# A change to a kernel

A Trainium2 kernel in raw Bass. Each change is traced through the code before it is run; then its result is given, and at the end why.

## The inputs

The reference program's inputs, by name, type and shape:

~~~text
L0_attn_a_x: float32 [4, 1024, 128]
L0_attn_a_Wqkv: float32 [384, 128]
L0_attn_a_bqkv: float32 [384]
L0_attn_a_Wo: float32 [128, 128]
L0_attn_a_bo: float32 [128]
L0_attn_b_W_in: float32 [2, 512, 128]
L0_attn_b_conv_w: float32 [2, 256, 4]
L0_attn_b_conv_b: float32 [2, 256]
L0_attn_b_W_x: float32 [2, 40, 256]
L0_attn_b_W_dt: float32 [2, 256, 8]
L0_attn_b_b_dt: float32 [2, 256]
L0_attn_b_A_log: float32 [2, 256, 16]
L0_attn_b_D: float32 [2, 256]
L0_attn_b_W_out: float32 [2, 128, 256]
L0_ffn_gate_weight: float32 [8, 128]
L0_ffn_shared_gate_up: float32 [1876, 128]
L0_ffn_shared_down: float32 [128, 938]
L0_ffn_experts_gate_up: float32 [8, 1876, 128]
L0_ffn_experts_down: float32 [8, 128, 938]
~~~

## The kernel

This version passes the check below. Parts that the changes do not touch are left out, as marked.

~~~python
from contextlib import ExitStack
import concourse.bass as bass
from concourse import mybir
import numpy as np
F32 = mybir.dt.float32
BF16 = mybir.dt.bfloat16
I32 = mybir.dt.int32
U32 = mybir.dt.uint32
ALU = mybir.AluOpType
ACT = mybir.ActivationFunctionType
AX = mybir.AxisListType
ds = bass.ds
P = 128
B, T, D = 4, 1024, 128
NT = B * T // P
# ... lines 16 to 23 left out
E, I = 8, 938
NC = -(-I // P)
# ... lines 26 to 29 left out
GU = 2 * FULL + TAIL
EXPERT = GU + NC * D
CA = 4
LODGERS = 8
SLOTS = 2 * NT + E - 1
UNROLL = 4
QUARTERS = 4
BATCH = 4
# ... lines 38 to 42 left out
NL, DI, NS, TAPS, RANK = 2, 256, 16, 4, 8
HALF = DI // P
# ... lines 45 to 50 stand in the diff
    eng.wait_ge(sem, value)
def hybrid_block_kernel(nc, a, out):
    ctx = ExitStack()
    with ctx:
# ... lines 55 to 58 left out
        X = sb("X", [P, NT * D])
        ident = sb("ident", [P, P])
        experts = sb("experts", [P, (E + 1) * EXPERT])
# ... lines 62 to 68 left out
        before = sb("before", [P, P])
# ... lines 70 to 87 left out
        def load_experts(sp):
            sp.dma_start(gateT[:], a["gateT"]).then_inc(experts_in, 16)
            for dst, name in shapes:
                sp.dma_start(dst[:], a[name]).then_inc(experts_in, 16)
            sp.dma_start(marks[:].rearrange("p k t -> p (k t)"), a["marks"]).then_inc(experts_in, 16)
# ... lines 93 to 98 stand in the diff
        spent = []
        spent_ffn = []
        shapes = [(ones_tile, "ones_tile"), (all_ones, "all_ones"), (before, "before"), (ahead, "ahead"),
                  (tile_number, "tile_number"), (tile_start, "tile_start"), (lane, "lane"), (spill, "spill")]
        EXPERTS_IN = 16 * (2 + len(shapes) + E + 1)
        def row_sums(dve, t):
# ... lines 105 to 114 stand in the diff
            dve.wait_ge(s_stats, nth * 2 - 1)
            dve.tensor_scalar(mu, mu, 0.5, None, ALU.mult)
            dve.tensor_scalar(var, var, 1.0 / D, EPS, ALU.mult, ALU.add)
            dve.scalar_tensor_tensor(gap, gap, 0.25, gap, ALU.mult, ALU.mult).then_inc(s_stats, 1)
            dve.wait_ge(s_stats, nth * 2)
            dve.tensor_tensor(var, var, gap, ALU.add).then_inc(s_var, 1)
        def inverses(dve, s_std, s_rstd, nth=1, of=whole):
            dve.wait_ge(s_std, nth)
            dve.reciprocal(of(rstd[:]), of(rstd[:])).then_inc(s_rstd, 1)
            dve.wait_ge(s_rstd, nth)
        def deviations(act, s_var, s_std, nth=1, of=whole):
            act.wait_ge(s_var, nth)
            act.activation(of(rstd[:]), of(rstd[:]), ACT.Sqrt).then_inc(s_std, 1)
        def layernorm(dve, dst, t):
            return dve.tensor_scalar(dst, X[:, ds(t * D, D)], mean[:, ds(t, 1)], rstd[:, ds(t, 1)], ALU.subtract, ALU.mult)
        def attention():
            scope = ExitStack()
            with scope:
                def tb(name, shape, dt=F32):
                    return sb(name, shape, dt, scope)
                def ts(name):
                    spent.append(sem("at_" + name, scope))
                    return spent[-1]
# ... lines 138 to 431 left out
        def ffn(n):
            scope = ExitStack()
            with scope:
                def tb(name, shape, dt=F32):
                    return sb(f"f{n}_" + name, shape, dt, scope)
                def ts(name):
                    made = sem(f"f{n}_" + name, scope)
                    if n == 0:
                        spent_ffn.append(made)
                    return made
# ... lines 442 to 457 left out
                with inner:
                    def tb(name, shape, dt=F32):
                        return sb(f"f{n}_" + name, shape, dt, inner)
# ... lines 461 to 500 left out
                    s_stats, s_var, s_std, s_rstd = ts("stats"), ts("var"), ts("std"), ts("rstd")
                    s_ln, s_turn, s_cols, s_logit = ts("ln"), ts("turn"), ts("cols"), ts("logit")
# ... lines 503 to 510 left out
                    GROUP = SEG // P
# ... lines 512 to 520 left out
                    def shared(chunk, end, groups, after=lambda g, c: None):
                        for k, g in enumerate(groups):
                            for c in range(NC):
# ... lines 524 to 529 stand in the diff
                            before(m)
                            for i in range(UNROLL):
                                body(m * UNROLL + i, i % 2, i)
# ... lines 533 to 538 left out
                    with nc.Block() as block:
                        @block.vector
                        def _(dve):
# ... lines 542 to 567 left out
                            def normalise():
                                dve.wait_ge(s_rexp, 1)
                                own(dve.tensor_reduce(red[:], probs, AX.X, ALU.add))
                                own(dve.reciprocal(red[:], red[:]))
                                own(dve.tensor_tensor(probs, probs, per_token(red[:]), ALU.mult))
# ... lines 573 to 691 left out
                            def combine(first, stop):
                                final = []
                                for j, g, w in SHARES[first:stop]:
# ... lines 695 to 697 left out
                                    ins = dve.scalar_tensor_tensor(X[:, j * D:(j + 1) * D], g[:, j, :], w[:, j:j + 1], X[:, j * D:(j + 1) * D],
# ... lines 699 to 702 left out
                                    row_sums(dve, j)
                            def beside_late(g, c):
# ... lines 705 to 710 stand in the diff
                                for j in range(NT - GROUP, NT):
                                    row_sums(dve, j)
                        @block.scalar
                        def _(act):
# ... lines 715 to 725 left out
                            def chunk(g, c, follows):
# ... lines 727 to 732 left out
                            def copy_out(g):
# ... lines 734 to 742 left out
                            def body(t, s, i):
                                if exists(t):
# ... lines 745 to 750 left out
                                    act.wait_ge(s_upB, t + 1)
                                    act.activation(gated[:, B_], GATE_B[:, 0:WB], ACT.Silu).then_inc(s_gB, 1)
# ... lines 753 to 759 stand in the diff
                            def turn(g):
                                wait(pe, s_cols, g - 1)
                                pe.wait_ge(s_ln, g + 1)
                                for i in range(GROUP):
                                    mm = pe.transpose((ta_ps, tb_ps)[g % 2][:, i * P:(i + 1) * P], rows[:, g * GROUP + i, :], ident[:])
                                mm.then_inc(s_turn, 1)
# ... lines 766 to 823 left out
                            def columns(where, rows, at, width):
                                return experts[0:rows, where + at:where + at + width] if isinstance(where, int) else experts[0:rows, ds(where + at, width)]
# ... lines 826 to 866 left out
                            if n:
                                pe.wait_ge(lodgers_in, 16 * LODGERS)
                            turn_in(0, 0)
                            pe.wait_ge(s_xS, GROUPS - LATE)
# ... lines 871 to 877 stand in the diff
                                for used in spent:
                                    sp.sem_clear(used)
# ... lines 880 to 886 left out
                            for q in range(2):
                                sp.wait_ge(s_home[q], (SLOTS + 1 - q) // 2 * 16)
                            for c in range(QUARTERS):
                                for q, g in enumerate((G0, G1)):
# ... lines 891 to 896 stand in the diff
                                    sp.wait_ge(s_sum, -(-2 * j.stop // COMBINED))
                                    if c == QUARTERS - 1:
                                        sp.wait_ge(s_xS, GROUPS)
                                    sp.dma_start(out.rearrange("(t p) d -> p t d", p=P)[:, j, :], X[:].rearrange("p (t d) -> p t d", d=D)[:, j, :]).then_inc(s_out, 16)
                                sp.wait_ge(s_out, 16 * QUARTERS)
                        @block.gpsimd
                        def _(pool):
# ... lines 904 to 934 left out
                            def turn(m):
                                found_tiles = UNROLL if not isinstance(m, int) or m < SLOTS // UNROLL else SLOTS % UNROLL
                                _, found = nc.values_load_multi_w_load_instructions(weights_at[0:1, ds(m, 1), 0:found_tiles], engines=[mybir.EngineType.Pool], min_val=0, max_val=(E - 1) * EXPERT)
                                for i, where in enumerate(found):
                                    t = m * UNROLL + i
                                    fetch(t, i % 2, where)
                                    if exists(t + 2):
                                        gather(t + 2, i % 2)
                                    if not isinstance(t, int) or t >= 2:
                                        home(t - 2, i % 2)
                            turn(0)
                            with pool.Fori(1, SLOTS // UNROLL) as m:
                                turn(m)
# ... lines 948 to 953 stand in the diff
                def tb(name, shape, dt=F32):
                    return sb("m_" + name, shape, dt, scope)
                def ts(name):
# ... lines 957 to 965 stand in the diff
                ACROSS_AT = {15: 2, 1: 5, 3: 8, 6: 11, 9: 14}
# ... lines 967 to 978 stand in the diff
                zu = tb("zu", [P, 2, 2 * HALF, SEG])
                parts = tb("parts", [3 * 32, 2, SEG], BF16)
                delta = tb("delta", [P, 2, HALF, SEG])
# ... lines 982 to 1004 stand in the diff
                rows_out = [nc.dram_tensor(f"m_rows_{k}", (2 * NS, SEG), F32, kind="Internal").ap() for k in range(2)]
                z = lambda U: zu[:, 1 - U % 2, 0:HALF, :]
                u = lambda U: zu[:, U % 2, HALF:2 * HALF, :]
                y = turned.rearrange("p (h t) -> p h t", h=HALF)
                ps = scope.enter_context(nc.psum_tensor("m_ps", [P, 8, SEG], F32))
                Y = ps[:, 0:HALF, :]
# ... lines 1011 to 1017 stand in the diff
                s_side0, s_side1, s_read0, s_read1 = ts("side0"), ts("side1"), ts("read0"), ts("read1")
                s_silu, s_rows, s_bc, s_rounded, s_less, s_parts = (ts(x) for x in ("silu", "rows", "bc", "rounded", "less", "parts"))
                s_soft, s_dt, s_dtu = ts("soft"), ts("dt"), ts("dtu")
                s_rows_out, s_b_rep, s_away, s_last, s_steps, s_shift = (ts(x) for x in ("rows_out", "b_rep", "away", "last", "steps", "shift"))
# ... lines 1022 to 1033 stand in the diff
                UNITS = lower[:LEAD] + [x for pair in zip(upper, lower[LEAD:]) for x in pair] + upper[len(lower) - LEAD:]
                N_UNITS = len(UNITS)
                STEPS = N_UNITS * NS
# ... lines 1037 to 1039 left out
                def columns_in(U, k):
                    l, s, t = UNITS[U]
                    at = PAD + t % C * SEG - HIST + k
                    return (xT if l == 0 else hT)[:, s, at:at + SEG]
# ... lines 1044 to 1052 stand in the diff
                    if V < N_UNITS:
                        uses0.append(("conv", V))
                        uses1.append(("conv", V))
# ... lines 1056 to 1065 left out
                nth0 = {use: k for k, use in enumerate(uses0)}
                nth1 = {use: k for k, use in enumerate(uses1)}
# ... lines 1068 to 1073 left out
                nth_away = {G: k for k, G in enumerate(G for G in range(STEPS) if G % NS in AWAY)}
                kept = [(U, n) for U in range(N_UNITS) if UNITS[U][2] % C < C - 1 for n in range(0, NS, 2)]
                nth_kept = {x: k for k, x in enumerate(kept)}
# ... lines 1077 to 1085 stand in the diff
                            sp.sem_clear(used)
                        for V in range(N_UNITS):
                            sp.wait_ge(s_bc, V + 1)
# ... lines 1089 to 1096 left out
                            for g in range(GROUPS):
                                Q = V * GROUPS + g
                                at = NS + g * C_GROUP
                                wait(sp, s_seen, (Q - C_RING + 1) * C_GROUP)
                                sp.dma_start(c_rep[:, Q % C_RING], rows_out[V % 2][at:at + C_GROUP, :].unsqueeze(0).to_broadcast([P, C_GROUP, SEG])).then_inc(s_c[Q % C_RING], 16)
                    @block.tensor
# ... lines 1103 to 1109 stand in the diff
                            mm.then_inc(s_side, 1)
                        def convolve(V, h, taps):
                            bank, s_side, s_read, nth = (SIDE0, s_side0, s_read0, nth0) if h == 0 else (SIDE1, s_side1, s_read1, nth1)
                            l = UNITS[V][0]
                            if taps[0] == 0:
# ... lines 1115 to 1118 left out
                                elif V:
# ... lines 1120 to 1122 left out
                                    else:
                                        pe.wait_ge(s_read1, nth1["turn", k] + 1)
                            for k in taps:
                                mm = pe.matmul(bank, conv_w[:, l, k, h * P:(h + 1) * P], columns_in(V, k), start=(k == 0), stop=(k == TAPS - 1))
                            if taps[-1] == TAPS - 1:
# ... lines 1128 to 1134 stand in the diff
                            for h in range(HALF):
                                mm = pe.matmul(SIDE1[0:XR], x_w[:, l * HALF + h, :], u(V)[:, h, :], start=(h == 0), stop=(h == HALF - 1))
# ... lines 1137 to 1145 left out
                        def gate(V, h):
                            bank, s_side, s_read, nth = (SIDE0, s_side0, s_read0, nth0) if h == 0 else (SIDE1, s_side1, s_read1, nth1)
# ... lines 1148 to 1219 left out
                        def project_out(W):
                            l = UNITS[W][0]
                            pe.wait_ge(s_y, W + 1)
                            if l < NL - 1:
                                for h in range(HALF):
                                    mm = pe.matmul(SIDE0, out_w[:, l * HALF + h, :], y[:, h, :], start=(h == 0), stop=(h == HALF - 1))
                            else:
                                for i in range(TILES):
# ... lines 1228 to 1237 stand in the diff
                        pe.wait_ge(s_w, WEIGHTS)
# ... lines 1239 to 1246 stand in the diff
                            rows_b(0, h)
                        for h in range(HALF):
# ... lines 1249 to 1255 stand in the diff
                            V, W = U + 1, U - 1
                            added = [m for m in ADDED[n] if m >= 0 or U]
# ... lines 1258 to 1299 left out
                    def _(act):
                        deviations(act, s_var, s_std)
                        def columns(k):
                            l, s, t = lower[k]
                            at = PAD + t % C * SEG
                            bank, s_side, s_read, nth = (SIDE0, s_side0, s_read0, nth0) if k < 2 else (SIDE1, s_side1, s_read1, nth1)
                            act.wait_ge(s_side, nth["turn", k] + 1)
                            act.activation(xT[:, s, at:at + SEG], bank, ACT.Copy).then_inc(s_read, 1)
                        def convolved(V, h):
                            bank, s_side, s_read, nth = (SIDE0, s_side0, s_read0, nth0) if h == 0 else (SIDE1, s_side1, s_read1, nth1)
                            lh = UNITS[V][0] * HALF + h
                            act.wait_ge(s_side, nth["conv", V] + 1)
                            act.activation(u(V)[:, h, :], bank, ACT.Identity, bias=conv_b[:, lh:lh + 1]).then_inc(s_read, 1)
# ... lines 1313 to 1319 stand in the diff
                            act.wait_ge(s_read0, nth0["gate", U] + 1)
                            act.wait_ge(s_read1, nth1["gate", U] + 1)
                            act.activation(z(U), z(U), ACT.Silu).then_inc(s_silu, 1)
                        def skipped(U):
# ... lines 1324 to 1330 stand in the diff
                        def round_high(V):
                            act.wait_ge(s_rows, V + 1)
                            wait(act, s_rows_out, 16 * V)
                            act.activation(bc[0:XR], SIDE1[0:XR], ACT.Copy).then_inc(s_bc, 1)
# ... lines 1335 to 1342 left out
                        def steps_in(V, h):
                            act.wait_ge(s_side0, nth0[f"dt{h}", V] + 1)
                            act.activation(delta[:, V % 2, h, :], SIDE0, ACT.Relu)
                            act.activation(delta_u[:, V % 2, h, :], SIDE0, ACT.Abs).then_inc(s_read0, 1)
# ... lines 1347 to 1353 stand in the diff
                            act.wait_ge(s_side, nth["gate", V] + 1)
                            act.activation(z(V)[:, h, :], bank, ACT.Copy).then_inc(s_read, 1)
# ... lines 1356 to 1376 left out
                        def scale(G):
# ... lines 1378 to 1382 left out
                            for i in range(TILES):
                                ins = act.activation(scaled[:, k % SCALED, i, :], across[:, i, :], ACT.Copy, scale=b_across[:, i * NS + n:i * NS + n + 1])
# ... lines 1385 to 1396 left out
                        def normalise(k):
                            l, s, t = lower[k]
                            act.wait_ge(s_added, k)
                            act.wait_ge(s_shift, 1)
                            for i in range(TILES):
                                j = tokens(s, t) + i
                                ins = act.activation(xn[:, i * P:(i + 1) * P], X[:, j * D:(j + 1) * D], ACT.Identity, scale=rstd[:, j:j + 1], bias=shift[:, j:j + 1])
                            ins.then_inc(s_ln, 1)
                        def keep(U, n):
# ... lines 1406 to 1427 stand in the diff
                        decays(1)
                        for h in range(HALF):
# ... lines 1430 to 1432 left out
                        scale(ACROSS[0])
                        for G in range(STEPS):
# ... lines 1435 to 1441 stand in the diff
                            if V < N_UNITS:
                                if n == Y_COPY:
                                    convolved(V, 0)
# ... lines 1445 to 1469 left out
                            if n == TURN and U + 2 < TURNS:
                                columns(U + 2)
                            if n in ACROSS_AT:
# ... lines 1473 to 1479 stand in the diff
                                    columns_b(V)
                                if n == DU_TURN:
                                    delta_u_across(V)
                            if n % 2 == 0 and ((U, n - 2) in nth_kept if n else (W, NS - 2) in nth_kept):
                                keep(*((U, n - 2) if n else (W, NS - 2)))
# ... lines 1485 to 1497 stand in the diff
                            pool.wait_ge(s_dtu, U + 1)
                            pool.wait_ge(s_b_rep, 16 * (U + 1))
                            wait(pool, s_state, (G - DECAYS + 1) * HALF)
                            pool.tensor_tensor(dA[:, n % DECAYS], delta_u[:, U % 2], b_rep[:, AWAY.index(n), :].unsqueeze(1).to_broadcast([P, HALF, SEG]), ALU.mult).then_inc(s_away, 1)
# ... lines 1502 to 1504 left out
                        for G in range(STEPS):
# ... lines 1506 to 1511 left out
                            pool.tensor_tensor(seen[:, n % SEEN], state[:, n % RING], c_rep[:, Q % C_RING, n % C_GROUP, :].unsqueeze(1).to_broadcast([P, HALF, SEG]), ALU.mult).then_inc(s_seen, 1)
                            V = U + 1
                            if n in AWAY_AT:
                                m = AWAY_AT[n] + (NS if AWAY_AT[n] < n else 0)
# ... lines 1516 to 1522 stand in the diff
                                pool.tensor_tensor(delta_u[:, V % 2], delta[:, V % 2], u(V), ALU.mult).then_inc(s_dtu, 1)
                            if n == TURN and U + 2 < TURNS:
                                add_input(U + 2)
                    @block.vector
                    def _(dve):
                        variances(dve, s_stats, s_var)
# ... lines 1529 to 1537 stand in the diff
                        def drive(G, h):
                            U, n = divmod(G, NS)
                            if n == 0:
                                dve.wait_ge(s_dtu, U + 1)
                            dve.wait_ge(s_b, nth_drive[G] * HALF + h + 1)
                            dve.tensor_tensor(PB[:, n % B_RING, h, :], delta_u[:, U % 2, h, :], PB[:, n % B_RING, h, :], ALU.mult).then_inc(s_drive, 1)
                        def scan(G, h):
# ... lines 1545 to 1559 left out
                                dve.wait_ge(s_last, nth_kept[UNITS.index((l, s, t - 1)), n // 2 * 2] + 1)
                                before_ = last[:, l, s, h, n:n + 1]
# ... lines 1562 to 1568 stand in the diff
                            if l == NL - 1:
                                at = tokens(s, t)
                                dve.wait_ge(s_added, min(2 * t + s + 1, TURNS))
                                dve.wait_ge(s_side0, nth0["out", W] + 1)
                                dve.tensor_tensor(X[:, at * D:at * D + SEG], X[:, at * D:at * D + SEG], SIDE0, ALU.add).then_inc(s_read0, 1)
# ... lines 1574 to 1594 stand in the diff
                            if G >= RING and ((G - RING) // NS, (G - RING) % NS // 2 * 2) in nth_kept:
                                dve.wait_ge(s_last, nth_kept[(G - RING) // NS, (G - RING) % NS // 2 * 2] + 1)
# ... lines 1597 to 1623 left out
    gate, up = np.split(gate_up, 2, 2)
# ... lines 1625 to 1642 left out
    o["m_spread"] = np.repeat(np.tile(np.eye(2 * NS)[:, :NS], (3, 1)), P, 1).astype(mybir.dt.np(BF16))
    o["m_minus"] = np.tile(-np.eye(2 * NS), (3, 1)).astype(mybir.dt.np(BF16))
# ... lines 1645 to 1673 left out
~~~

## The check

Each version is built for the chip and then run in the instruction-level simulator with its race detector on. The run must end, and the outputs must be finite and agree with the reference within bounds. A version can fail by a data race, a semaphore race, a deadlock, NaN or inf, wrong values, a read of memory that it has not written, or a refusal by the build. The simulator fills memory that was never written with NaN and refuses most reads of bytes that still belong to an earlier tile.

## Change 1, to the kernel above

~~~diff
--- before.py
+++ after.py
@@ -45,6 +45,9 @@
 STREAMS = 2
 XR = 2 * NS + RANK
 SEG = 512
+PAD = 4
+WIDE = PAD + T
+DECAYS = 8
 def wait(eng, sem, value):
     if isinstance(value, int) and value <= 0:
         return
@@ -93,6 +96,18 @@
             for n in range(E, -1, -1):
                 load_expert(sp, n, experts_in)
         lodgers_in = sem("lodgers_in")
+        spare = experts[:, (E - LODGERS) * EXPERT:E * EXPERT]
+        room = [0]
+        def lodge(columns, rows=P):
+            room[0] += columns
+            return spare[0:rows, room[0] - columns:room[0]]
+        scan_xT = lodge(STREAMS * WIDE).rearrange("p (s t) -> p s t", s=STREAMS)
+        conv_w = lodge(NL * TAPS * DI).rearrange("p (l k d) -> p l k d", l=NL, k=TAPS)
+        conv_b, skip, decay = lodge(NL * HALF), lodge(NL * HALF), lodge(NL * HALF * NS)
+        xn = lodge(SEG)
+        dA = lodge(DECAYS * HALF * SEG).rearrange("p (r h t) -> p r h t", r=DECAYS, h=HALF)
+        in_wT = dA[:, 0].rearrange("p h t -> p (h t)")[:, 0:NL * DI]
+        first_weights = [(in_wT, "m_inT"), (conv_b, "m_conv_b"), (skip, "m_skip"), (decay, "m_A_log")]
         row_summed = sem("row_summed")
         s_out = sem("s_out")
         summed = [0]
@@ -105,10 +120,10 @@
             dve.bn_stats(row_stats[:, ds(t, 1), :], X[:, ds(t * D, D)]).then_inc(row_summed, 1)
         def whole(x):
             return x
-        def variances(dve, s_stats, s_var, of=whole, nth=1):
+        def variances(dve, s_stats, s_var, of=whole, nth=1, done=None):
             halves, mu, var, gap = of(row_stats[:]), of(mean[:]), of(rstd[:]), of(apart[:])
             at = lambda k: halves[..., k]
-            dve.wait_ge(row_summed, summed[0])
+            dve.wait_ge(row_summed, done or summed[0])
             dve.tensor_tensor(mu, at(1), at(4), ALU.add)
             dve.tensor_tensor(gap, at(1), at(4), ALU.subtract)
             dve.tensor_tensor(var, at(2), at(5), ALU.add).then_inc(s_stats, 1)
@@ -524,6 +539,11 @@
                                 chunk(g, c, k > 0)
                                 after(g, c)
                         end(groups[-1])
+                    FIRST_TILES = lambda x: x[:, 0:GROUP]
+                    if n == 0:
+                        s_pre, s_pads, s_first_stats, s_first_var, s_first_std, s_first_rstd, s_first_ln, s_first_turn = (
+                            ts(x) for x in ("pre", "pads", "first_stats", "first_var", "first_std", "first_rstd", "first_ln", "first_turn"))
+                        s_first_cols = ts("first_cols")
                     EARLY_GROUPS, LATE_GROUPS = range(GROUPS - LATE), range(GROUPS - LATE, GROUPS)
                     def run(fori, body, before=lambda m: None):
                         def turn(m):
@@ -705,6 +725,17 @@
                                 k = (g - LATE_GROUPS[0]) * NC + c - COMBINE_AFTER
                                 if 0 <= k * COMBINED < len(SHARES):
                                     combine(k * COMBINED, (k + 1) * COMBINED)
+                                if n == 0 and k == 2:
+                                    variances(dve, s_first_stats, s_first_var, FIRST_TILES, 1, summed[0] + GROUP)
+                                if n == 0 and k == 3:
+                                    inverses(dve, s_first_std, s_first_rstd, 1, FIRST_TILES)
+                                    dve.wait_ge(s_pre, 16 * (1 + len(first_weights)))
+                                    for t in range(GROUP):
+                                        ins = layernorm(dve, xn[:, t * P:(t + 1) * P], t)
+                                    ins.then_inc(s_first_ln, 1)
+                                if n == 0 and 4 <= k < 4 + NL:
+                                    l = k - 4
+                                    dve.tensor_tensor(conv_w[:, l], conv_w[:, l], in_wT[:, l * DI:(l + 1) * DI].unsqueeze(1).to_broadcast([P, TAPS, DI]), ALU.mult)
                             shared(chunk, end, LATE_GROUPS, beside_late)
                             if n == 0:
                                 dve.wait_ge(s_xS, GROUPS)
@@ -753,7 +784,13 @@
                                     act.activation(gated[HIGH, Z], GATE_Z, ACT.Silu).then_inc(s_gZ, 1)
                             next_columns(0, 0)
                             run(act.Fori, body)
-                            shared(chunk, copy_out, LATE_GROUPS)
+                            def beside_late(g, c):
+                                if n == 0 and (g, c) == (LATE_GROUPS[0], NC - 1):
+                                    deviations(act, s_first_var, s_first_std, 1, FIRST_TILES)
+                                if n == 0 and (g, c) == (LATE_GROUPS[1], 3):
+                                    act.wait_ge(s_first_turn, 1)
+                                    act.activation(scan_xT[:, 0, PAD:PAD + SEG], tb_ps[:], ACT.Copy).then_inc(s_first_cols, 1)
+                            shared(chunk, copy_out, LATE_GROUPS, beside_late)
                         @block.tensor
                         def _(pe):
                             pe.wait_ge(experts_in, EXPERTS_IN)
@@ -871,7 +908,13 @@
                             run(pe.Fori, body, find)
                             pe.wait_ge(s_late, 1)
                             pe.wait_ge(s_y, SLOTS)
-                            shared(chunk, end, LATE_GROUPS)
+                            def beside_late(g, c):
+                                if n == 0 and (g, c) == (LATE_GROUPS[1], 2):
+                                    pe.wait_ge(s_first_ln, 1)
+                                    for t in range(GROUP):
+                                        mm = pe.transpose(tb_ps[:, t * P:(t + 1) * P], xn[:, t * P:(t + 1) * P], ident[:])
+                                    mm.then_inc(s_first_turn, 1)
+                            shared(chunk, end, LATE_GROUPS, beside_late)
                         @block.sync
                         def _(sp):
                             if n == 0:
@@ -891,6 +934,10 @@
                                     j = slice(c * NT // QUARTERS, (c + 1) * NT // QUARTERS)
                                     sp.dma_start(g[:, j, :],
                                                  expert_out[n][q * B * T:(q + 1) * B * T, :].rearrange("(t p) d -> p t d", p=P)[:, j, :]).then_inc(s_g[c], 16)
+                                if n == 0 and c == 0:
+                                    sp.dma_start(conv_w.rearrange("p l k d -> p (l k d)"), a["m_taps"].to_broadcast([P, NL * TAPS * DI])).then_inc(s_pre, 16)
+                                    for dst, name in first_weights:
+                                        sp.dma_start(dst, a[name]).then_inc(s_pre, 16)
                             if n == 1:
                                 for c in range(QUARTERS):
                                     j = slice(c * NT // QUARTERS, (c + 1) * NT // QUARTERS)
@@ -948,6 +995,9 @@
                             turn(SLOTS // UNROLL)
                             for t in range(SLOTS - 2, SLOTS):
                                 home(t, t % 2)
+                            if n == 0:
+                                pool.wait_ge(s_pre, 16 * (1 + len(first_weights)))
+                                pool.memset(scan_xT[:, :, 0:PAD], 0.0).then_inc(s_pads, 1)
         def mamba():
             scope = ExitStack()
             with scope:
@@ -957,9 +1007,7 @@
                     return sem("m_" + name, scope)
                 C = T // SEG
                 HIST = TAPS - 1
-                PAD = 4
-                WIDE = PAD + T
-                RING, DECAYS, B_RING, SEEN, C_GROUP, C_RING, SCALED = 4, 8, 2, 4, 2, 4, 2
+                RING, B_RING, SEEN, C_GROUP, C_RING, SCALED = 4, 2, 4, 2, 4, 2
                 AWAY = (4, 12)
                 AWAY_AT = {15: 4, 6: 12}
                 ACROSS = (2, 5, 8, 11, 14)
@@ -967,12 +1015,9 @@
                 TILES = SEG // P
                 DT_ROWS = RANK + 1
                 GROUPS = NS // C_GROUP
-                conv_w = tb("conv_w", [P, NL, TAPS, DI])
                 gateT_w = tb("gateT_w", [P, NL * DI])
-                conv_b = tb("conv_b", [P, NL * HALF])
                 x_w = tb("x_w", [P, NL * HALF, XR])
                 dt_w = tb("dt_w", [2 * NS + DT_ROWS, NL * DI])
-                skip = tb("skip", [P, NL * HALF])
                 out_w = tb("out_w", [P, NL * HALF, D])
                 spread = tb("spread", [3 * 32, NS * P], BF16)
                 minus = tb("minus", [3 * 32, 32], BF16)
@@ -982,23 +1027,14 @@
                 delta_u = tb("delta_u", [P, 2, HALF, SEG])
                 state = tb("state", [P, RING, HALF, SEG])
                 seen = tb("seen", [P, SEEN, HALF, SEG])
-                spare = experts[:, (E - LODGERS) * EXPERT:E * EXPERT]
-                room = [0]
-                def lodge(columns, rows=P):
-                    room[0] += columns
-                    return spare[0:rows, room[0] - columns:room[0]]
-                xT = lodge(STREAMS * WIDE).rearrange("p (s t) -> p s t", s=STREAMS)
-                hT = lodge(STREAMS * WIDE).rearrange("p (s t) -> p s t", s=STREAMS)
+                xT = scan_xT
+                hT = tb("hT", [P, STREAMS, WIDE])[:]
                 c_rep = lodge(C_RING * C_GROUP * SEG).rearrange("p (r n t) -> p r n t", r=C_RING, n=C_GROUP)
                 b_rep = lodge(len(AWAY) * SEG).rearrange("p (n t) -> p n t", n=len(AWAY))
                 shift = lodge(NT)
                 bc = lodge(SEG, 2 * NS + DT_ROWS)
-                dA = lodge(DECAYS * HALF * SEG).rearrange("p (r h t) -> p r h t", r=DECAYS, h=HALF)
-                in_wT = dA[:, 0].rearrange("p h t -> p (h t)")[:, 0:NL * DI]
                 turned = lodge(HALF * SEG)
-                xn = lodge(SEG)
                 last = lodge(NL * STREAMS * HALF * NS).rearrange("p (l s h n) -> p l s h n", l=NL, s=STREAMS, h=HALF)
-                decay = lodge(NL * HALF * NS)
                 across = lodge(TILES * DI).rearrange("p (i d) -> p i d", d=DI)
                 b_across = lodge(TILES * NS)
                 scaled = lodge(SCALED * TILES * DI).rearrange("p (r i d) -> p r i d", r=SCALED, d=DI)
@@ -1011,7 +1047,7 @@
                 PB = ps[:, HALF:HALF + B_RING * HALF, :].rearrange("p (r h) t -> p r h t", h=HALF)
                 SIDES = ps[:, 6:8, :]
                 SIDE0, SIDE1 = ps[:, 6, :], ps[:, 7, :]
-                s_w_first, s_w, s_skipped, s_zero, s_conv_w = ts("w_first"), ts("w"), ts("skipped"), ts("zeroed"), ts("conv_w")
+                s_w, s_skipped, s_zero, s_halves, s_first_dt = ts("w"), ts("skipped"), ts("zeroed"), ts("halves"), ts("first_dt")
                 s_stats, s_var, s_std, s_rstd = ts("stats"), ts("var"), ts("std"), ts("rstd")
                 s_exp_A, s_neg_A = ts("exp_A"), ts("neg_A")
                 s_ln, s_added = ts("ln"), ts("added")
@@ -1022,12 +1058,10 @@
                 s_c = [ts(f"c{r}") for r in range(C_RING)]
                 s_b, s_drive, s_decay, s_state, s_seen, s_acc = ts("b"), ts("drive"), ts("decay"), ts("state"), ts("seen"), ts("acc")
                 s_turned, s_back, s_y = ts("turned"), ts("back"), ts("y")
-                s_scaled, s_upright = ts("scaled"), ts("upright")
-                first_weights = [(in_wT, "m_inT"), (conv_b[:], "m_conv_b"), (skip[:], "m_skip"), (decay, "m_A_log")]
-                weights = [(gateT_w[:], "m_gateT"),
-                           (x_w[:].rearrange("p a r -> p (a r)"), "m_xT"), (dt_w[2 * NS:2 * NS + DT_ROWS, :], "m_dtT"),
-                           (out_w[:].rearrange("p a d -> p (a d)"), "m_outT"), (spread[:], "m_spread"), (minus[:], "m_minus")]
-                FIRST_WEIGHTS, WEIGHTS = 16 * (len(first_weights) + 1), 16 * len(weights)
+                s_scaled, s_upright, s_hT = ts("scaled"), ts("upright"), ts("hT")
+                weights = [(x_w[:].rearrange("p a r -> p (a r)"), "m_xT"), (dt_w[2 * NS:2 * NS + DT_ROWS, :], "m_dtT"), (minus[:], "m_minus"),
+                           (spread[:], "m_spread"), (gateT_w[:], "m_gateT"), (out_w[:].rearrange("p a d -> p (a d)"), "m_outT")]
+                WEIGHTS = 16 * len(weights)
                 LEAD = 3
                 lower = [(0, s, t) for t in range(B // STREAMS * C) for s in range(STREAMS)]
                 upper = [(1, s, t) for l, s, t in lower]
@@ -1044,9 +1078,9 @@
                 CONVOLVED = {15: (0, (0, 1)), 0: (0, (2, 3)), 2: (1, (0, 1, 2)), 3: (1, (3,))}
                 GATED = (10, 12)
                 Y_COPY, BACK, SILU, OUT, ROWS, DT, SOFT, SKIP, DELTA, DELTA_U, GATE, B_TURN, TURN, DU_TURN, SKIPPED = 2, 4, 4, 5, 6, (7, 8), 9, 11, 9, 11, (9, 12), 12, 13, 14, 8
-                DECAYED = [[2, 3], [5], [6], [4], [], [7, 8], [9], [10], [11], [], [13], [14, 12], [15], [], [NS], [NS + 1]]
+                DECAYED = [[2, 3], [5], [6], [4], [], [7, 8], [9], [10], [11], [], [13], [12], [14], [15], [NS], [NS + 1]]
                 ADDED = [[-2], [-1], [], [0], [1], [2], [3], [], [4], [5, 6], [7], [8], [9], [10], [11, 12], [13]]
-                uses0 = [("turn", 0), ("conv", 0), ("turn", 1), ("gate", 0), ("b", 0), ("du", 0)]
+                uses0 = [("conv", 0), ("turn", 1), ("gate", 0), ("b", 0), ("du", 0)]
                 uses1 = [("conv", 0), ("gate", 0), ("du", 0)]
                 for U in range(N_UNITS):
                     V = U + 1
@@ -1077,9 +1111,6 @@
                 with nc.Block() as block:
                     @block.sync
                     def _(sp):
-                        sp.dma_start(conv_w[:].rearrange("p l k d -> p (l k d)"), a["m_taps"].to_broadcast([P, NL * TAPS * DI])).then_inc(s_w_first, 16)
-                        for dst, name in first_weights:
-                            sp.dma_start(dst, a[name]).then_inc(s_w_first, 16)
                         for dst, name in weights:
                             sp.dma_start(dst, a[name]).then_inc(s_w, 16)
                         for used in spent_ffn:
@@ -1103,7 +1134,7 @@
                     def _(pe):
                         def turn(k):
                             bank, s_side, s_read, nth = (SIDE0, s_side0, s_read0, nth0) if k < 2 else (SIDE1, s_side1, s_read1, nth1)
-                            pe.wait_ge(s_ln, k + 1)
+                            pe.wait_ge(s_ln, k)
                             wait(pe, s_read, nth["turn", k])
                             for i in range(TILES):
                                 mm = pe.transpose(bank[:, i * P:(i + 1) * P], xn[:, i * P:(i + 1) * P], ident[:])
@@ -1128,7 +1159,8 @@
                                 mm.then_inc(s_side, 1)
                         def rows_of(V):
                             l = UNITS[V][0]
-                            pe.wait_ge(s_silu, V + 1)
+                            wait(pe, s_silu, V)
+                            pe.wait_ge(s_read0, nth0["conv", V] + 1)
                             pe.wait_ge(s_read1, nth1["conv", V] + 1)
                             if V >= 2:
                                 pe.wait_ge(s_y, V - 1)
@@ -1228,10 +1260,6 @@
                                     for h in range(HALF):
                                         mm = pe.matmul(SIDE0[:, i * P:(i + 1) * P], y[:, h, i * P:(i + 1) * P], out_w[:, l * HALF + h, :], start=(h == 0), stop=(h == HALF - 1))
                             mm.then_inc(s_side0, 1)
-                        turn(0)
-                        pe.wait_ge(s_read0, nth0["turn", 0] + 1)
-                        pe.wait_ge(s_zero, 2)
-                        pe.wait_ge(s_conv_w, 1)
                         convolve(0, 0, range(TAPS))
                         convolve(0, 1, range(TAPS))
                         turn(1)
@@ -1239,8 +1267,7 @@
                         rows_of(0)
                         pe.wait_ge(s_bc, 1)
                         for h in range(HALF):
-                            mm = pe.matmul(PB[:, 1, h, :], dt_w[2 * NS:2 * NS + DT_ROWS, h * P:(h + 1) * P], bc[2 * NS:2 * NS + DT_ROWS, :], start=True, stop=True)
-                        mm.then_inc(s_steps, 1)
+                            pe.matmul(PB[:, 1, h, :], dt_w[2 * NS:2 * NS + DT_ROWS, h * P:(h + 1) * P], bc[2 * NS:2 * NS + DT_ROWS, :], start=True, stop=True).then_inc(s_steps, 1)
                         subtract(0, 0)
                         subtract(0, 1)
                         for h in range(HALF):
@@ -1249,7 +1276,7 @@
                             gate(0, h)
                         turn_b(0)
                         turn_delta_u(0)
-                        pe.wait_ge(s_conv_w, NL)
+                        pe.wait_ge(s_hT, 1)
                         convolve(1, *CONVOLVED[NS - 1])
                         for G in range(STEPS):
                             U, n = divmod(G, NS)
@@ -1313,7 +1340,7 @@
                         def silu(V):
                             act.wait_ge(s_read0, nth0["conv", V] + 1)
                             act.wait_ge(s_read1, nth1["conv", V] + 1)
-                            both = zu[:, V % 2] if V else u(V)
+                            both = zu[:, V % 2]
                             act.activation(both, both, ACT.Silu).then_inc(s_silu, 1)
                             act.preload_act_table_set("natural_log_exp_and_others")
                         def silu_gate(U):
@@ -1324,7 +1351,8 @@
                             l = UNITS[U][0]
                             if U:
                                 act.wait_ge(s_side0, nth0["out", U - 1] + 1)
-                            act.wait_ge(s_silu, U + 1)
+                            wait(act, s_silu, U)
+                            act.wait_ge(s_read1, nth1["conv", U] + 1)
                             for h in range(HALF):
                                 ins = act.activation(y[:, h, :], u(U)[:, h, :], ACT.Copy, scale=skip[:, l * HALF + h:l * HALF + h + 1])
                             ins.then_inc(s_skipped, 1)
@@ -1347,7 +1375,7 @@
                         def soft(V):
                             act.wait_ge(s_read0, nth0["dt1", V] + 1)
                             act.activation(delta_u[:, V % 2], delta_u[:, V % 2], ACT.Exp, scale=-1.0).then_inc(s_soft, 1)
-                            act.wait_ge(s_soft, V * 2 + 1)
+                            act.wait_ge(s_soft, V * 2 - 1)
                             act.activation(delta_u[:, V % 2], delta_u[:, V % 2], ACT.Ln, bias=1.0).then_inc(s_soft, 1)
                         def gated(V, h):
                             bank, s_side, s_read, nth = (SIDE0, s_side0, s_read0, nth0) if h == 0 else (SIDE1, s_side1, s_read1, nth1)
@@ -1406,22 +1434,31 @@
                             l, s, t = UNITS[U]
                             act.wait_ge(s_state, (U * NS + n + 2) * HALF)
                             act.activation(last[:, l, s, :, n:n + 2].rearrange("p h n -> p n h"), state[:, n % RING:n % RING + 2, :, SEG - 1], ACT.Copy).then_inc(s_last, 1)
-                        columns(0)
-                        act.wait_ge(s_w_first, FIRST_WEIGHTS)
+                        act.preload_act_table_set("silu_and_others")
+                        for h, (s_side, s_read, nth) in enumerate(((s_side0, s_read0, nth0), (s_side1, s_read1, nth1))):
+                            act.wait_ge(s_side, nth["conv", 0] + 1)
+                            act.activation(u(0)[:, h, :], SIDES[:, h, :], ACT.Silu, bias=conv_b[:, h:h + 1]).then_inc(s_read, 1)
+                        act.preload_act_table_set("natural_log_exp_and_others")
                         act.activation(decay[:], decay[:], ACT.Exp).then_inc(s_exp_A, 1)
-                        for h in range(HALF):
-                            convolved(0, h)
-                        silu(0)
-                        act.wait_ge(s_zero, 2)
+                        act.wait_ge(s_zero, 1)
                         round_high(0)
-                        act.wait_ge(s_steps, 1)
-                        act.activation(delta_u[:, 0], PB[:, 1], ACT.Abs).then_inc(s_steps, 1)
-                        act.wait_ge(s_steps, 2)
-                        act.activation(delta_u[:, 0], delta_u[:, 0], ACT.Exp, scale=-1.0).then_inc(s_soft, 1)
-                        act.wait_ge(s_soft, 1)
-                        act.activation(delta_u[:, 0], delta_u[:, 0], ACT.Ln, bias=1.0).then_inc(s_soft, 1)
+                        def absolute(h):
+                            act.wait_ge(s_steps, h + 1)
+                            act.activation(delta_u[:, 0, h, :], PB[:, 1, h, :], ACT.Abs).then_inc(s_halves, 1)
+                        def exponential(h, done):
+                            act.wait_ge(s_halves, done)
+                            act.activation(delta_u[:, 0, h, :], delta_u[:, 0, h, :], ACT.Exp, scale=-1.0).then_inc(s_halves, 1)
+                        def logarithm(h, done):
+                            act.wait_ge(s_halves, done)
+                            act.activation(delta_u[:, 0, h, :], delta_u[:, 0, h, :], ACT.Ln, bias=1.0).then_inc(s_halves, 1)
+                        absolute(0)
                         round_middle(0)
+                        exponential(0, 1)
+                        absolute(1)
                         round_low(0)
+                        logarithm(0, 2)
+                        exponential(1, 3)
+                        logarithm(1, 5)
                         columns(1)
                         act.wait_ge(s_neg_A, 1)
                         decays(0)
@@ -1435,7 +1472,7 @@
                             U, n = divmod(G, NS)
                             V, W = U + 1, U - 1
                             for m in DECAYED[n]:
-                                if m not in AWAY and (m < NS or V < N_UNITS):
+                                if m != AWAY[0] and (m < NS or V < N_UNITS):
                                     decays(U * NS + m)
                             if n == Y_COPY and W >= 0:
                                 turn_y(W)
@@ -1473,7 +1510,7 @@
                                 m = ACROSS_AT[n] + (NS if ACROSS_AT[n] < n else 0)
                                 if U * NS + m < STEPS:
                                     scale(U * NS + m)
-                            if n + 1 in AWAY:
+                            if n + 1 == AWAY[0]:
                                 decays(G + 1)
                             if V < N_UNITS:
                                 if n == TURN:
@@ -1485,13 +1522,11 @@
                         turn_y(N_UNITS - 1)
                     @block.gpsimd
                     def _(pool):
-                        for pad in (xT, hT):
-                            ins = pool.memset(pad[:, :, 0:PAD], 0.0)
-                        ins.then_inc(s_zero, 1)
+                        pool.memset(hT[:, :, 0:PAD], 0.0).then_inc(s_hT, 1)
                         def add_input(k):
                             l, s, t = lower[k]
                             at = tokens(s, t) * D
-                            pool.wait_ge(s_ln, k + 1)
+                            wait(pool, s_ln, k)
                             pool.tensor_tensor(X[:, at:at + SEG], X[:, at:at + SEG], xn[:], ALU.add).then_inc(s_added, 1)
                         def drive(G):
                             U, n = divmod(G, NS)
@@ -1516,7 +1551,7 @@
                                 if U * NS + m < STEPS:
                                     drive(U * NS + m)
                             if n == DELTA and V < N_UNITS:
-                                pool.wait_ge(s_soft, V * 2 + 2)
+                                pool.wait_ge(s_soft, V * 2)
                                 pool.tensor_tensor(delta[:, V % 2], delta[:, V % 2], delta_u[:, V % 2], ALU.add).then_inc(s_dt, 1)
                             if n == DELTA_U and V < N_UNITS:
                                 pool.wait_ge(s_dt, V + 1)
@@ -1529,9 +1564,7 @@
                         inverses(dve, s_std, s_rstd)
                         def normalise(k):
                             l, s, t = lower[k]
-                            if k:
-                                dve.wait_ge(s_side0, nth0["turn", k - 1] + 1)
-                                dve.wait_ge(s_added, k)
+                            dve.wait_ge(s_added, k)
                             for i in range(TILES):
                                 ins = layernorm(dve, xn[:, i * P:(i + 1) * P], tokens(s, t) + i)
                             ins.then_inc(s_ln, 1)
@@ -1562,7 +1595,7 @@
                             dve.tensor_tensor_scan(state[:, n % RING, h, :], decay_, drive_, before_, ALU.mult, ALU.add).then_inc(s_state, 1)
                         def gate_y(W):
                             dve.wait_ge(s_back, W + 1)
-                            dve.wait_ge(s_silu, W + 2)
+                            dve.wait_ge(s_silu, W + 1)
                             dve.tensor_tensor(y, z(W), SIDES, ALU.mult).then_inc(s_y, 1)
                         def add_out(W):
                             l, s, t = UNITS[W]
@@ -1574,21 +1607,28 @@
                                 dve.wait_ge(s_read0, nth0["out", W] + 1)
                                 for i in range(TILES):
                                     row_sums(dve, at + i)
-                        normalise(0)
+                        dve.memset(bc[2 * NS:2 * NS + DT_ROWS, :], 1.0).then_inc(s_zero, 1)
+                        normalise(1)
                         dve.scalar_tensor_tensor(shift[:], mean[:], -1.0, rstd[:], ALU.mult, ALU.mult).then_inc(s_shift, 1)
-                        dve.wait_ge(s_w_first, FIRST_WEIGHTS)
-                        for l in range(NL):
-                            dve.tensor_tensor(conv_w[:, l], conv_w[:, l], in_wT[:, l * DI:(l + 1) * DI].unsqueeze(1).to_broadcast([P, TAPS, DI]), ALU.mult).then_inc(s_conv_w, 1)
-                        normalise(1)
-                        dve.memset(bc[2 * NS:2 * NS + DT_ROWS, :], 1.0).then_inc(s_zero, 1)
                         dve.wait_ge(s_exp_A, 1)
                         dve.tensor_scalar(decay[:], decay[:], -1.0, None, ALU.mult).then_inc(s_neg_A, 1)
-                        dve.wait_ge(s_soft, 2)
-                        dve.scalar_tensor_tensor(delta[:, 0], PB[:, 1], 0.0, delta_u[:, 0], ALU.max, ALU.add).then_inc(s_dt, 1)
-                        dve.wait_ge(s_dt, 1)
-                        dve.tensor_tensor(delta_u[:, 0], delta[:, 0], u(0), ALU.mult).then_inc(s_dtu, 1)
-                        for h in range(HALF):
-                            drive(0, h)
+                        def first_delta(h, done, s_done):
+                            dve.wait_ge(s_halves, done)
+                            dve.scalar_tensor_tensor(delta[:, 0, h, :], PB[:, 1, h, :], 0.0, delta_u[:, 0, h, :], ALU.max, ALU.add).then_inc(s_done, 1)
+                        def first_product(h, s_ready, ready, s_done):
+                            dve.wait_ge(s_ready, ready)
+                            dve.tensor_tensor(delta_u[:, 0, h, :], delta[:, 0, h, :], u(0)[:, h, :], ALU.mult).then_inc(s_done, 1)
+                        def first_drive(h):
+                            dve.wait_ge(s_b, h + 1)
+                            dve.tensor_tensor(PB[:, 0, h, :], delta_u[:, 0, h, :], PB[:, 0, h, :], ALU.mult).then_inc(s_drive, 1)
+                        first_delta(0, 4, s_first_dt)
+                        first_product(0, s_first_dt, 1, s_first_dt)
+                        first_delta(1, 6, s_dt)
+                        first_product(1, s_dt, 1, s_dtu)
+                        dve.wait_ge(s_first_dt, 2)
+                        first_drive(0)
+                        dve.wait_ge(s_dtu, 1)
+                        first_drive(1)
                         for G in range(STEPS):
                             U, n = divmod(G, NS)
                             wait(dve, s_seen, G - RING + 1)
~~~

### Trace

1. Hunks in order.
 - Constants: PAD, WIDE and DECAYS become global.
 - Allocation: scan_xT, conv_w, conv_b, skip, decay, xn, dA and in_wT are carved from `experts` at the top.
 - `variances` gains `done`.
 - ffn(0): nine new semaphores. Late chunks on DVE, ACT and PE normalise, transpose and copy tiles 0..3. SP loads the first weights, and Pool zeroes the scan_xT pads.
 - mamba buffers: hT moves to its own buffer.
 - mamba semaphores: s_w_first and s_conv_w go; s_halves, s_first_dt and s_hT come; s_zero drops to one.
 - DECAYED is reordered and decays(12) moves. ("turn", 0) leaves uses0. Counts on s_ln, s_silu and s_soft shift by one unit.
 - Unit 0's silu, delta and drive are split by half.

2. Space. The spare region loses hT (2*1028 = 2056 columns) and gains conv_w (2*4*256 = 2048), conv_b (4) and skip (4): net 0. The mamba scope gains hT, 8224 bytes, and loses 8192 + 16 + 16 = 8224 bytes: net 0. Neither region grows.

3. Does the DMA into the spare region overwrite routed expert weights still in use? LODGERS equals E, so spare is experts 0..7, and the shared expert at E*EXPERT is outside it. SP has passed `sp.wait_ge(s_home[q], (SLOTS + 1 - q) // 2 * 16)` for both q, so every routed output is home before `then_inc(s_pre, 16)` is issued. Each output follows its own matmuls. xn is written after DVE waits s_pre at 16*5. scan_xT is written by ACT after s_first_turn, which follows s_first_ln. Pool's pads also wait s_pre and touch columns 0..3, while ACT writes 4..515. Five DMAs increment s_pre, and only the full 80 is waited for. Whether G0 or G1 overlay the experts is not printed.

4. First-tile statistics. `row_sums` does not change summed[0], so `summed[0] + GROUP` asks for four more bn_stats than the earlier base, if the unprinted update comes after this block. At k=2 three combines have been issued. COMBINED, LATE and COMBINE_AFTER are not printed; tiles 0..3 need the first 12 shares, so COMBINED >= 4 suffices. Chain with nth=1: s_first_stats 1, 2; s_first_var 1; ACT Sqrt gives s_first_std 1; DVE reciprocal gives s_first_rstd 1 and waits for it. The slices cover only tiles 0..3 of mean, rstd and apart, whose ffn normalisation belongs to an early group.

5. Can the late helpers block each other? ACT waits after late chunk 7, PE after late chunk 10, ACT again after 11. DVE must reach k=2 by about chunk 7 and k=3 by about chunk 10. That depends on COMBINE_AFTER, unprinted; for values from 2 to 5 no cycle forms. The use of tb_ps by late chunks is unprinted too. The new write and its read are ordered by s_first_turn, and the last turn into tb_ps belongs to group 7, whose columns late chunks need.

6. conv_w. Both layers are multiplied at k=4 and 5, after s_pre on the same engine. The block end precedes mamba's `convolve(0, ...)`. in_wT shares dA slot 0, rewritten only by decays in mamba. The removed s_conv_w waits are covered by that block boundary.

7. s_ln and xn. Pool's add_input(0) passes `wait(pool, s_ln, 0)` and gives s_added 1. DVE normalise(1) waits s_added 1, writes xn, s_ln 1. PE turn(1) waits 1, Pool add_input(1) waits 1. ACT normalise(2) waits s_added 2 and comes after columns(1), which waited for turn 1; s_ln becomes 2, and turn(2) waits 2. The removed wait on turn(k-1) concerned turn 0, finished in the previous block. Counts agree.

8. SIDE0. With turn 0 gone, conv 0 has index 0, turn 1 index 1. turn(1) waits s_read0 >= 1, given by ACT's Silu of half 0. rows_of(0) waits s_read0 >= 1 and s_read1 >= 1 before it reads u(0) and writes SIDE1. For V=0, `elif V` is false, so the printed branch asks nothing of turn 0.

9. s_silu. silu(1) now gives 1. rows_of(1) waits 1; gate_y(0) waits 1, which is silu(1) covering z(0); skipped(1) waits 1. For skipped(0) the s_read1 wait is on the later of two ACT instructions. The Trainium skill's PSUM page calls ScalarE's queue strict FIFO, so half 0 is done too. The last gate_y(W=N_UNITS-1) waits N_UNITS: silu gives N_UNITS-1 and silu_gate one more. It closes.

10. s_soft. soft(1): Exp gives 1, it waits 2*1-1 = 1, Ln gives 2, Pool waits 2. Last unit V: 2V-1, then 2V. Right.

11. s_halves in ACT order: abs0 = 1; exp0 waits 1, = 2; abs1 = 3; log0 waits 2, = 4; exp1 waits 3, = 5; log1 waits 5, = 6. DVE waits 4 for half 0 and 6 for half 1. PE increments s_steps per half, and absolute(h) waits h+1. PB[:, 1, 0] and PB[:, 1, 1] are separate banks, so the PE write of half 1 beside the ACT read of half 0 does not collide.

12. DVE tail: s_first_dt 1 after delta 0, 2 after product 0; s_dt 1 after delta 1; s_dtu 1 after product 1. Each product waits its delta; first_drive(0) waits s_first_dt 2, first_drive(1) waits s_dtu 1. Totals of s_dt, s_dtu and s_drive stay 1, 1, 2.

13. s_zero. DVE's memset of bc rows 32..40 gives 1, ACT waits 1 before round_high writes rows 0..39, PE follows s_bc. hT pads: PE waits s_hT 1 before unit 1, well before layer 1. Stream 1's xT pads came from ffn(0).

14. DECAYED. Emission at n=10: 13; n=11: 12 in the loop, no longer excluded since only AWAY[0]=4 is; n=12: 14; n=13: 15. At n=3, decays(4) still comes at the end. The list order equals emission order, as before with [14, 12]. No step 0..15 is missing or doubled. The waits inside decays are unprinted. Starting 12 earlier in step 11 can need at most scans of earlier steps, whose decays (10 at n=7, 11 at n=8) are already issued.

15. Semaphores: nine plus three come, two go. The added ffn ones go into spent_ffn and are cleared in mamba, after their block. How ids are handed out is not printed.

16. Forecast. Every printed count and ownership closes. The riskiest new access is the load of first weights and xn into expert space during ffn(0), closed by the s_home waits before s_pre. The remaining doubt lies in unprinted late-chunk constants, tb_ps use and buffer overlays. A pass is the likelier result; a race or a deadlock in ffn(0) would be the first alternative.

Verdict before the run: it passes the check (chance of passing: 77 in 100).

### Result

The version passed the check.

## Why change 1 passed

A near version failed with a semaphore race:

~~~text
SemaphoreRace: Pool (I-5363) waits for semaphore $183 f0_pre >= 16, which can be met by SP (I-4989) (incremented it to 16) and also by SP (I-4993) (incremented it to 80): on hardware the wait may pass after either.
~~~

From that version to this one:

~~~diff
--- before.py
+++ after.py
@@ -997,5 +997,5 @@
                                 home(t, t % 2)
                             if n == 0:
-                                pool.wait_ge(s_pre, 16)
+                                pool.wait_ge(s_pre, 16 * (1 + len(first_weights)))
                                 pool.memset(scan_xT[:, :, 0:PAD], 0.0).then_inc(s_pads, 1)
         def mamba():
@@ -1596,5 +1596,5 @@
                         def gate_y(W):
                             dve.wait_ge(s_back, W + 1)
-                            dve.wait_ge(s_silu, W + 2)
+                            dve.wait_ge(s_silu, W + 1)
                             dve.tensor_tensor(y, z(W), SIDES, ALU.mult).then_inc(s_y, 1)
                         def add_out(W):
~~~

The easiest place to break is the early load into expert space. SP reaches the five DMAs only after `sp.wait_ge(s_home[q], (SLOTS + 1 - q) // 2 * 16)` for both `q`, so the routed experts are spent. One goes to `conv_w` and four come from `first_weights`; all add 16 to `s_pre`, 16 * 5 = 80 in all. Pool then takes `pool.wait_ge(s_pre, 16 * (1 + len(first_weights)))` before `pool.memset(scan_xT[:, :, 0:PAD], 0.0)`, the same total DVE waits for before it writes `xn`.

The near version differs in two lines. One, `dve.wait_ge(s_silu, W + 2)` in `gate_y`, is a separate fault that the message does not name: by step 9 `s_silu` ends at N_UNITS, while the last `gate_y` would wait for N_UNITS + 1. The other is the reported one: it had `pool.wait_ge(s_pre, 16)`. The message names that pair: the wait can be met by SP I-4989, which brought the count to 16, and by SP I-4993, which brought it to 80. The deciding rule is behind the message: with DMA increments on one semaphore, an increment that a `>=` wait did not count must be ordered after the wait or after the increments that the wait counted, and nothing orders the five loads so. The Trainium skill's DMA page gives the hardware side: engines finish independently, so an intermediate value on a shared semaphore does not say which DMA landed. Only the total of 80 needs all five.

The pads are not a target of these DMAs, and every increment follows the `s_home` waits. By the code, the short wait alone would likely leave the memset harmless on a chip; not run.

The trace in hindsight. The forecast was right. Step 3 decided it: five DMAs increment `s_pre`, and "only the full 80 is waited for", 16 * (1 + 4) = 80, on DVE and Pool alike. Steps 4 and 5 rested on left-out values of `COMBINED`, `LATE` and `COMBINE_AFTER` and on unprinted uses of `tb_ps`. Step 3 left the overlay of G0 and G1 open, step 14 the waits inside `decays`, step 15 the semaphore ids. For the simulator the pass settles these: no deadlock between the late helpers, no race on `tb_ps` or the spare region, no refusal for semaphores. It settles nothing about the chip.

To carry over. When loads are moved earlier and several DMAs that nothing orders share one semaphore, recount them and check that every waiting engine, including one that only clears pads, waits for the full total.
